# A change to a kernel

A Trainium2 kernel in raw Bass. Each change is traced through the code before it is run; then its result is given, and at the end why.

## The inputs

From the reference program:

~~~python
kernel_name = 'mk_gnn_resnorm_d2_gnn_r8_f4b518'
~~~

The reference program's inputs, by name, type and shape:

~~~text
x: float32 [6250, 160]
src: int32 [100000]
dst: int32 [100000]
edge_attr_10: float32 [100000, 10]
edge_attr_32: float32 [100000, 32]
edge_attr_4: float32 [100000, 4]
node_vec1: float32 [6250, 1]
L0_gnn_W1: float32 [64, 8, 64]
L0_gnn_W2: float32 [32, 8, 64]
L0_gnn_W3: float32 [64, 8, 32]
L0_gnn_W4: float32 [32, 8, 32]
L0_gnn_Wm: float32 [160, 160]
L0_gnn_bm: float32 [160]
L0_gnn_Wu: float32 [320, 160]
L0_gnn_bu: float32 [160]
L1_gnn_W_si0: float32 [64, 64]
L1_gnn_W_si1: float32 [32, 32]
L1_gnn_W_l1_0: float32 [64, 64]
L1_gnn_W_l1_1: float32 [32, 32]
L1_gnn_W_l2_00: float32 [64, 64]
L1_gnn_W_l2_10: float32 [32, 64]
L1_gnn_W_l2_01: float32 [64, 32]
L1_gnn_W_l2_11: float32 [32, 32]
L1_gnn_W_fc1: float32 [10, 100]
L1_gnn_W_fc2: float32 [100, 192]
~~~

## The kernel

This version passes the check below. Parts that the changes do not touch are left out, as marked.

~~~python
import math
from contextlib import ExitStack
import concourse.bass as bass
from concourse import mybir
F32 = mybir.dt.float32
I32 = mybir.dt.int32
BF16 = mybir.dt.bfloat16
ALU = mybir.AluOpType
ACT = mybir.ActivationFunctionType
AX = mybir.AxisListType
P = 128
NODES, EDGES = 6250, 100000
BLOCKS = 50
NODE_ROWS = BLOCKS * P
TILES = 784
PAD_NODE = NODES
CHUNK = 16
CHUNKS = TILES // CHUNK
BATCH = 4
BATCHES = TILES // BATCH
# ... lines 21 to 33 stand in the diff
S, V, D = 64, 32, 160
ROWS = 18
SLOTS = ROWS * P
LEAST = 14 * P
NB = 32
GW = NB * D
MW = D + 1
RW = D + 2
UW = 384
COPIES = 4
EPS = 1e-5
# ... lines 45 to 51 left out
    def step(self, ins):
        self.n += 1
        return ins.then_inc(self.sem, 1)
    def settle(self):
        self.eng.wait_ge(self.sem, self.base + self.n)
    def link(self, ins):
        self.step(ins)
        self.settle()
def unrolled(eng, tiles, unroll, *stages, at_body=None):
    most = max(lead for lead, _ in stages)
    for step in range(-most, 0):
        for lead, fn in stages:
            if step + lead >= 0:
                fn((step + lead) // unroll, (step + lead) % unroll)
    for step in range(tiles):
        if at_body and step % unroll == 0:
            at_body(step // unroll)
        for lead, fn in stages:
            if step + lead < tiles:
                fn((step + lead) // unroll, (step + lead) % unroll)
# ... lines 72 to 74 left out
    for step in range(-most, 0):
# ... lines 76 to 82 left out
    for step in range(loops * unroll, tiles):
# ... lines 84 to 94 left out
def build_program(nc, t, out):
    ctx = ExitStack()
    with ctx:
        def sb(name, shape, dt=F32, where=ctx):
            return where.enter_context(nc.sbuf_tensor(name, shape, dt))
# ... lines 100 to 103 left out
        def dram(name, shape):
            return nc.dram_tensor(name, shape, F32).ap()
        v = Shared()
        v.sb, v.ps, v.sem = sb, ps, sem
        v.products = dram("products", (NODE_ROWS, GW))
        v.sums0 = [dram(f"sums0_{r}", (TABLE_ROWS, MW)) for r in range(COPIES)]
# ... lines 110 to 115 stand in the diff
        v.batch_word = nc.dram_tensor("batch_word", (1, BATCHES + 1), I32).ap()
        v.near_rows = nc.dram_tensor("near_rows", (1, TILES * P), BF16).ap()
        v.ident = sb("ident", [P, P])
# ... lines 119 to 132 left out
        v.w_node1 = sb("w_node1", [V, 64])
        v.w_out0 = sb("w_out0", [96, S])
        v.w_out1 = sb("w_out1", [96, V])
# ... lines 136 to 142 stand in the diff
        v.before = sb("before", [P, P])
        v.earlier = sb("earlier", [P, CHUNK, CHUNK])
        v.held = [sb(f"held{k}", [P, FAST_BLOCKS]) for k in range(2)]
# ... lines 146 to 149 left out
        v.quarter_node = sb("quarter_node", [P, WINDOW])
        v.words = sb("words", [1, BATCHES + 1], I32)
# ... lines 152 to 158 stand in the diff
        setup_phase(nc, t, v)
# ... lines 160 to 165 stand in the diff
    with ExitStack() as local:
        sb = lambda name, shape, dt=F32: v.sb(name, shape, dt, local)
# ... lines 168 to 184 left out
        cleared = v.sem("setup_cleared", local)
# ... lines 186 to 190 left out
        with nc.Block() as block:
            @block.sync
            def _(sp):
                def load(dst, src):
                    n_loads[0] += 1
                    sp.dma_start(dst, src).then_inc(loaded, 16)
# ... lines 197 to 214 left out
                load(v.src_int[:], t["src_cols"])
                load(v.dst_int[:], t["dst_cols"])
                load(v.a_col[:], t["a_cols"])
                sp.dma_start(lengths[:], t["e10_t"].rearrange("r e -> (r e)").rearrange("(p q) -> p q", p=P)).then_inc(lengths_in, 16)
                sp.wait_ge(zeroed, 2)
                for j in range(3):
# ... lines 221 to 232 stand in the diff
                for n in range(3):
                    sp.wait_ge(split, 2 * n + 1)
                    sp.dma_start(v.length_parts[10 * n:10 * n + 10, :].rearrange("r e -> (r e)").rearrange("(p q) -> p q", p=P), parts[n][:]).then_inc(parts_out, 16)
                sp.wait_ge(cleared, 16)
                sp.wait_ge(parts_out, 48)
            @block.gpsimd
            def _(pool):
                pool.memset(v.ident[:], 0.0).then_inc(filled, 1)
# ... lines 241 to 306 left out
            def _(pe):
                pe.wait_ge(loaded, 16 * n_loads[0])
                for m, (m0, m1) in enumerate(((0, P), (P, MW))):
                    pe.matmul(psum[0:m1 - m0, m, 0:D], v.wm_t[:, 0, m0:m1], v.wu_bot[:, 0, :], start=True, stop=False)
                    last = pe.matmul(psum[0:m1 - m0, m, 0:D], v.wm_t[0:32, 1, m0:m1], v.wu_bot[0:32, 1, :],
                                     start=False, stop=True)
                last.then_inc(merged, 1)
def products_phase(nc, t, v):
    with ExitStack() as local:
# ... lines 316 to 337 left out
        with nc.Block() as block:
# ... lines 339 to 353 left out
            def _(sp):
                sp.wait_ge(blank, 2)
                sp.sem_inc(g_free, 2)
                def load(i, k):
                    b = i * 2 + k
                    sp.wait_ge(banks_full, b * 2 + 2)
                    sp.dma_start(xs[k][:], t["x_t"][0:S, bass.ds(b * P, P)]).then_inc(x_in[k], 16)
                    sp.dma_start(xv[k][:], t["x_t"][S:D, bass.ds(b * P, P)]).then_inc(x_in[k], 16)
# ... lines 362 to 410 left out
            def _(dve):
                dve.sem_inc(dve_done, 2)
                dve.sem_inc(rank_chain, 8)
                with dve.Fori(0, BLOCKS // 2) as i:
                    for k in range(2):
# ... lines 416 to 439 left out
                        at = bass.ds(b * CHUNK, CHUNK)
                        chain.step(dve.scalar_tensor_tensor(v.slot[:, at], v.bucket[:, at], float(SLOTS), place[:], ALU.mult, ALU.add))
def windows_phase(nc, t, v):
    with ExitStack() as local:
# ... lines 444 to 489 left out
        with nc.Block() as block:
# ... lines 491 to 519 left out
            def _(dve):
# ... lines 521 to 530 left out
                nodes = grid[:].rearrange("c j e -> c (j e)")
# ... lines 532 to 558 left out
                dve.tensor_tensor(near[:], grid[:], ints[:, 1, :].unsqueeze(2).broadcast_to([CHUNKS, CHUNK, P]), ALU.subtract).then_inc(near_ready, 1)
# ... lines 560 to 564 left out
                chain.link(dve.tensor_tensor(fall[:, 0:1], nodes[:, CHUNK * P - 1:], next_first[:], ALU.is_gt))
                chain.link(dve.tensor_reduce(fall[:, 1:2], falls[:, 0:CHUNK * P - 1], AX.X, ALU.max))
                chain.step(dve.tensor_tensor(fall[:, 2:3], fall[:, 0:1], fall[:, 1:2], ALU.add))
                dve.wait_ge(nodes_in, 64)
                for n in range(4):
                    chain.step(dve.tensor_scalar(junk[:, n, 0:P], edge_nodes[:, n, :], bound[:, n:n + 1], None, ALU.is_lt, ALU.add, accum_out=inside[:, n:n + 1]))
# ... lines 571 to 576 stand in the diff
                dve.wait_ge(held_summed, 1)
                chain.step(dve.tensor_scalar(misfit[:, 0:1], violations[0:FAST_BLOCKS, 16:17], float(SLOTS), 0.0, ALU.subtract, ALU.max))
                chain.link(dve.tensor_scalar(misfit[:, 1:2], violations[0:FAST_BLOCKS, 16:17], -1.0, float(LEAST), ALU.mult, ALU.add))
                chain.link(dve.tensor_scalar(misfit[:, 2:3], misfit[:, 1:2], 0.0, None, ALU.max))
                dve.tensor_tensor(misfit[:, 3:4], misfit[:, 0:1], misfit[:, 2:3], ALU.add).then_inc(misfit_ready, 1)
# ... lines 582 to 586 left out
            def _(pe):
                pe.wait_ge(counted, 1)
                pe.matmul(violations[0:FAST_BLOCKS, 16:17], v.held[BLOCKS % 2][:], v.ones[:, 0:1], start=True, stop=True).then_inc(held_summed, 1)
# ... lines 590 to 592 left out
                pe.matmul(violations[0:1, 0:1], misfit[:, 3:4], v.ones[0:FAST_BLOCKS, 0:1], start=False, stop=True).then_inc(violations_summed, 1)
# ... lines 594 to 606 left out
def layer0(nc, t, v):
    with ExitStack() as local:
        U = COPIES
        N = 4
# ... lines 611 to 616 left out
        rows = [big[:, NB * k:NB * k + NB, :] for k in range(2)]
# ... lines 618 to 663 left out
        zeroed, cleared = chunk_in
# ... lines 665 to 669 left out
        stores = [v.sem(f"n_stores{k}", local) for k in range(N)]
# ... lines 671 to 678 left out
        sums_turned = v.sem("n_sums_turned", local)
# ... lines 680 to 688 left out
        with nc.Block() as block:
            def nodes_sync(sp, fast):
                sp.sem_inc(stored, N)
                def load_rows(i, k):
                    b = i * N + k
                    if fast:
                        sp.wait_ge(agg_full, b + 1)
                        sp.dma_start(placed_rows[k], v.placed[bass.ds(b * SLOTS, SLOTS), :].rearrange("(p j) d -> p j d", p=P)).then_inc(blocks_in[k], 16)
                    else:
                        sp.wait_ge(sums_full, b + 1)
                        for r in range(COPIES):
                            sp.dma_start(tables[k][:, r, :], v.sums0[r][bass.ds(b * P, P), :]).then_inc(blocks_in[k], 16)
                def load(i, k):
                    at = bass.ds((i * N + k) * P, P)
                    sp.wait_ge(raw_chain, (i * N + k) * 3 + 1)
                    sp.dma_start(x[k][:], t["x"][at, :]).then_inc(loads[k], 16)
                    sp.dma_start(xs[k][:], t["x_t"][0:S, at]).then_inc(loads[k], 16)
# ... lines 706 to 714 stand in the diff
                def load_batch(i, h):
                    sp.wait_ge(built, i * 4 + h + 1)
                    edges = bass.ds(i * (CHUNK * P) + h * (4 * P), 4 * P)
# ... lines 718 to 725 left out
                sp.sem_inc(agg_full, N)
                nodes_sync(sp, True)
            def slow_sync(sp):
                sp.wait_ge(zeroed, 1)
                for r in range(COPIES):
                    for h in range(3):
                        sp.dma_start(v.sums0[r].rearrange("(p a) d -> p (a d)", p=P)[:, h * 17 * MW:(h + 1) * 17 * MW], flat[:, 0:17 * MW]).then_inc(cleared, 16)
# ... lines 733 to 780 left out
            def nodes_vector(dve, fast):
# ... lines 782 to 785 left out
                def select(i, k):
# ... lines 787 to 789 left out
                    for g in range(3):
                        part = slice(6 * g, 6 * g + 6)
                        last = dve.tensor_tensor(hot[k % 2][:, part, :], v.count_row[:].unsqueeze(1).broadcast_to([P, 6, P]),
# ... lines 793 to 803 left out
                def norm(i, k):
# ... lines 805 to 808 left out
                    mean, scale = stats[k][:, 6:7], stats[k][:, 10:11]
# ... lines 810 to 814 left out
                def finish(i, k):
# ... lines 816 to 823 left out
                    own = v.own[:, bass.ds(b, 1), :].rearrange("p a d -> p (a d)")
# ... lines 825 to 831 left out
            def fast_vector(dve):
                dve.memset(message[:, :, D:MW], 1.0).then_inc(ones_set, 1)
                dve.sem_inc(built, 4)
                def build(i, h):
# ... lines 836 to 843 left out
                    for j in range(WINDOW):
                        last = dve.scalar_tensor_tensor(spread[h % 2][:, j, :], p_node[h % 2][:], v.quarter_node[:, j:j + 1],
# ... lines 846 to 875 left out
            def nodes_tensor(pe, fast):
# ... lines 877 to 908 left out
                def turn_xn(i, k):
# ... lines 910 to 914 left out
                    for c in range(3):
                        last = pe.transpose(p_xn[k % 2][0:V, 1 + c, :], xn_parts[k][:, S + 32 * c:S + 32 * c + 32], v.ident[:])
                    last.then_inc(xn_full, 1)
                def outputs(i, k):
# ... lines 919 to 922 left out
                    for c in range(3):
                        last = pe.matmul(p_out[k % 2][:, 128 + 64 * c:192 + 64 * c], xn_v[k][:, c, :], v.w_node1[:], start=True, stop=True)
# ... lines 925 to 929 left out
            def fast_tensor(pe):
# ... lines 931 to 942 left out
                def expand(i, k):
# ... lines 944 to 951 left out
                    for j in range(WINDOW):
                        last = pe.matmul(p_msg[q][:, 0:D], spread[h % 2][:, j, q * P:q * P + P], windows[:, bass.ds(slot + j, 1), :].rearrange("p a b -> p (a b)"),
# ... lines 954 to 1013 left out
            def slow_scalar(act):
                with act.Fori(0, TILES // U) as i:
                    for k in range(U):
# ... lines 1017 to 1019 left out
                        act.copy(total[:, k, :], summed[k][:, 0:MW]).then_inc(totals, 1)
# ... lines 1021 to 1024 left out
def layer1_edges(nc, t, v):
    with ExitStack() as local:
# ... lines 1027 to 1034 left out
        hidden = v.sb("hidden", [100, U, P], F32, local)
        R = 10
# ... lines 1037 to 1053 stand in the diff
        msg = v.sb("e_msg", [P, U, 4, 96], F32, local)
        total = v.sb("e_total", [P, U, UW], F32, local)
# ... lines 1056 to 1059 left out
        p_bhid, p_trans, p_rad, p_acc, p_res = bank[0], bank[1], bank[2:6], bank[6:8], bank[1]
        y_in = [v.sem(f"y_in{k}", local) for k in range(Y_RING)]
        hid_full = v.sem("hid_full", local)
        hid_done = v.sem("hid_done", local)
        rad_full = v.sem("rad_full", local)
        columns = v.sem("columns", local)
        weighed = v.sem("weighed", local)
        sums_taken = v.sem("sums_taken", local)
        sums_turned = v.sem("sums_turned", local)
        turned_taken = v.sem("turned_taken", local)
        combined = v.sem("combined", local)
        added = v.sem("added", local)
# ... lines 1072 to 1074 left out
        rec_in, lengths_in = edges_in + [v.sem(f"e_rec_in{k}", local) for k in range(U, REC_RING)], scattered
# ... lines 1076 to 1082 left out
        prep_chain = columns
        hidden_psum = sums_taken
        hidden_ready = sums_turned
        sums_ready = turned_taken
        totals = combined
        scatter_done = added
# ... lines 1089 to 1094 stand in the diff
        ALL = SMALL_BLOCKS * TPB
        def block_end(fn):
            def at(i, k):
# ... lines 1098 to 1106 stand in the diff
            def fast_sync(sp):
                sp.sem_inc(hid_full, 4)
                sp.sem_inc(weighed, BODY)
                def load_block(i, q):
                    b = i * SUBS + q
                    first = sp.value_load(v.block_start[b:b + 1, :], min_val=0, max_val=TILES * P)
                    edges = bass.ds(first, BLOCK_EDGES)
# ... lines 1114 to 1120 stand in the diff
                    for h in range(TABLE_ROWS // P // 3):
                        sp.dma_start(v.sums1[r].rearrange("(p a) d -> p (a d)", p=P)[:, h * 3 * UW:(h + 1) * 3 * UW],
                                     msg[:, 0:3, :, :].rearrange("p a g c -> p (a g c)")).then_inc(cleared, 16)
                with sp.Fori(0, TILES // U) as i:
                    for k in range(U):
                        tile = i * U + k
                        sp.wait_ge(sums_ready, tile + 1)
                        sp.dma_start(attr[:, k, :], t["e4_cols"][:, bass.ds(tile, 1), :].rearrange("p a b -> p (a b)")).then_inc(edges_in[k], 16)
                        sp.dma_start(lengths[:, k, :], t["e10_t"][:, bass.ds(tile * P, P)]).then_inc(edges_in[k], 16)
                        sp.dma_start(targets[:, k, :], t["dst_rows"][bass.ds(tile, 1), :].broadcast_to([P, P])).then_inc(edges_in[k], 16)
# ... lines 1131 to 1142 left out
            def slow_gpsimd(pool):
# ... lines 1144 to 1151 left out
                def scatter(i, k):
                    pool.wait_ge(totals, i * U + k + 1)
                    pool.sem_inc(passed, 1)
                    pool.indirect_dma_start(v.sums1[k][:, :], bass.IndirectOffsetOnAxis(target_idx[k][:, 0:1], 0),
                                            total[:, k, :], None, compute_op=ALU.add).then_inc(scattered[k], 16)
# ... lines 1157 to 1163 left out
            def fast_vector(dve):
                for q in range(LENGTHS_RING):
                    dve.memset(b_lengths[q][:], 0.0).then_inc(padded, 1)
# ... lines 1167 to 1180 stand in the diff
                def tile_after(i, q):
# ... lines 1182 to 1212 stand in the diff
            def slow_vector(dve):
                dve.memset(msg[:], 0.0).then_inc(zeroed, 1)
                dve.wait_ge(cleared, CLEARS)
                dve.sem_inc(parts_dve, 2)
                def prepare(i, k):
# ... lines 1218 to 1223 left out
                    dve.tensor_copy(source_idx[k][:], v.src_int[:, bass.ds(tile, 1)]).then_inc(idx_ready, 1)
# ... lines 1225 to 1248 left out
            def fast_tensor(pe):
                pe.sem_inc(added, BODY)
                pe.sem_inc(rad_full, 2 * TPB)
                pe.sem_inc(sums_turned, 2)
                pe.sem_inc(combined, 1)
                def hide(i, k):
# ... lines 1255 to 1257 left out
                    b = i * SUBS + q
                    if c == 0:
                        pe.wait_ge(lengths_in[b % LENGTHS_RING], 48 * (b // LENGTHS_RING) + 48)
                    pe.wait_ge(hid_done, b * 2 + c + 1)
# ... lines 1262 to 1299 stand in the diff
                def hide(i, k):
                    pe.wait_ge(edges_in[k], i * 48 + 48)
                    pe.wait_ge(hidden_ready, i * U + k + 1)
                    pe.matmul(p_hid[k % 2][0:100, 0:P], v.fc1[:], lengths[:, k, :], start=True, stop=True).then_inc(hidden_psum, 1)
                def radial(i, k):
# ... lines 1305 to 1307 left out
                    pe.matmul(p_w[k % 2][:, 0:192], hidden[:, k, :], v.fc2[:], start=True, stop=True).then_inc(rad_full, 1)
# ... lines 1309 to 1318 left out
            def fast_scalar(act):
                act.sem_inc(hid_done, 1)
                act.sem_inc(sums_taken, 2)
                act.sem_inc(turned_taken, 1)
                act.wait_ge(padded, LENGTHS_RING)
                def load_lengths(b):
                    first = act.value_load(v.block_start[b:b + 1, :], min_val=0, max_val=TILES * P)
                    for n in range(3):
                        act.dma_start(b_lengths[b % LENGTHS_RING][32 * n:32 * n + 30, :], v.length_parts[:, bass.ds(first, BLOCK_EDGES)]).then_inc(lengths_in[b % LENGTHS_RING], 16)
                for b in range(LENGTHS_RING):
                    load_lengths(b)
                def rectify(i, k):
                    q, c = k // TPB, k % TPB
                    if c > 1:
                        return
                    b = i * SUBS + q
# ... lines 1335 to 1352 stand in the diff
                def rectify(i, k):
                    tile = i * U + k
                    act.wait_ge(hidden_psum, tile + 1)
                    act.wait_ge(sums_ready, tile + 1)
                    act.activation(hidden[:, k, :], p_hid[k % 2][0:100, 0:P], ACT.Relu).then_inc(hidden_ready, 1)
                def weigh(i, k):
# ... lines 1359 to 1361 left out
                    for c in range(3):
                        last = act.activation(msg[:, k, 1 + c, 0:S], prod[:, k, 1, :], ACT.Copy, scale=attr[:, k, 1 + c:2 + c])
                    last.then_inc(parts_act, 1)
                def copy_totals(i, k):
# ... lines 1366 to 1368 left out
                    act.copy(total[:, k, :], p_sum[k][:, 0:UW]).then_inc(totals, 1)
# ... lines 1370 to 1373 left out
def layer1_nodes(nc, t, v, out):
    with ExitStack() as local:
        sb = lambda name, shape: [v.sb(f"{name}{k}", shape, F32, local) for k in range(2)]
        sums, sums_t = sb("f_sums", [P, COPIES, UW]), sb("f_sums_t", [96, 512])
# ... lines 1378 to 1380 left out
        spread_ready = v.sem("f_spread_ready", local)
        root_ready = v.sem("f_root_ready", local)
        part_ready = v.sem("f_part_ready", local)
        fast_stores = v.sem("f_fast_stores", local)
        passed = v.sem("f_passed", local)
        loads = [v.sem(f"f_loads{k}", local) for k in range(2)]
        stores = [fast_stores, v.sem("f_stores1", local)]
        stored, pe_steps, act_steps = spread_ready, root_ready, part_ready
        dve_chain = v.sem("f_dve_chain", local)
        var_ready = v.sem("f_var_ready", local)
        res_ready = v.sem("f_res_ready", local)
# ... lines 1392 to 1399 stand in the diff
                    body(i, (0, 1))
                body(FULL // 2, (0,))
# ... lines 1402 to 1409 stand in the diff
                def body(i, ks):
                    for k in ks:
                        at = bass.ds((i * 2 + k) * P, P)
                        sp.wait_ge(stored, i * 2 + k + 1)
                        for r in range(COPIES):
                            sp.dma_start(sums[k][:, r, :], v.sums1[r][at, :]).then_inc(loads[k], 16)
                    for k in ks:
                        sp.wait_ge(res_ready, i * 2 + k + 1)
                        rows = P if len(ks) == 2 else NODES - FULL * P
                        sp.dma_start(out[bass.ds((i * 2 + k) * P, rows), :], res[k][0:rows, :]).then_inc(stores[k], 16)
                        sp.wait_ge(stores[k], i * 16 + 16)
# ... lines 1421 to 1427 left out
            def slow_tensor(pe):
                def body(i, ks):
                    for k in ks:
                        b = i * 2 + k
                        pe.wait_ge(loads[k], i * 16 * LOADS + 16 * LOADS)
                        for g in range(4):
                            for r in range(COPIES):
                                last = pe.matmul(p_t[k][0:96, P * g:P * g + P], sums[k][:, r, 96 * g:96 * g + 96], v.ident[:],
# ... lines 1436 to 1439 left out
                        for c in range(3):
                            last = pe.matmul(p_o[k][:, S + 32 * c:S + 32 * c + 32], sums_t[k][:, P * (c + 1):P * (c + 2)], v.w_out1[:],
# ... lines 1442 to 1447 left out
            def fast_scalar(act):
                act.wait_ge(spread_ready, 1)
                act.activation(deviation[:], variance[:], ACT.Sqrt).then_inc(root_ready, 1)
            def slow_scalar(act):
                def body(i, ks):
                    for k in ks:
                        b = i * 2 + k
                        act.wait_ge(pe_steps, b * 2 + 1)
                        act.copy(sums_t[k][:], p_t[k][0:96, :]).then_inc(act_steps, 1)
                        act.wait_ge(var_ready, b + 1)
                        act.activation(stats[k][:, 9:10], stats[k][:, 8:9], ACT.Sqrt).then_inc(act_steps, 1)
                blocks(act, body)
            @block.scalar
# ... lines 1461 to 1473 stand in the diff
                    for k in ks:
                        b = i * 2 + k
                        a = v.a_col[:, bass.ds(b, 1)]
                        chain = Chain(dve, dve_chain, b * STEPS)
                        dve.wait_ge(pe_steps, b * 2 + 2)
                        own = v.own[:, bass.ds(b, 1), :].rearrange("p a d -> p (a d)")
# ... lines 1480 to 1491 left out
def kernel(**inputs):
# ... lines 1493 to 1496 left out
    def padded(w, rows, fill=0):
        p = np.full((rows,) + w.shape[1:], fill, w.dtype)
        p[:w.shape[0]] = w
        return p
# ... lines 1501 to 1509 left out
    arrays = {
# ... lines 1511 to 1513 left out
        "src_cols": src.reshape(TILES, P).T, "dst_cols": dst.reshape(TILES, P).T,
        "dst_flat": padded(a["dst"], EB, PAD_NODE).reshape(EB, 1),
        "e32_t": e32.T,
        "e32_cols": e32.reshape(TILES, P, NB).transpose(1, 0, 2),
        "e4_cols": padded(a["edge_attr_4"], EP).reshape(TILES, P, 4).transpose(1, 0, 2),
        "e10_t": padded(a["edge_attr_10"], EB).T,
# ... lines 1520 to 1525 stand in the diff
        "w_node0": np.concatenate([a["L1_gnn_W_l1_0"], a["L1_gnn_W_si0"]], axis=1),
        "w_node1": np.concatenate([a["L1_gnn_W_l1_1"], a["L1_gnn_W_si1"]], axis=1),
        "w_out0": np.concatenate([a["L1_gnn_W_l2_00"], a["L1_gnn_W_l2_10"]]),
        "w_out1": np.concatenate([a["L1_gnn_W_l2_01"], a["L1_gnn_W_l2_11"]]),
        "fc1": a["L1_gnn_W_fc1"], "fc2": a["L1_gnn_W_fc2"],
# ... lines 1531 to 1537 left out
~~~

## The check

Each version is built for the chip and then run in the instruction-level simulator with its race detector on. The run must end, and the outputs must be finite and agree with the reference within bounds. A version can fail by a data race, a semaphore race, a deadlock, NaN or inf, wrong values, a read of memory that it has not written, or a refusal by the build. The simulator fills memory that was never written with NaN and refuses most reads of bytes that still belong to an earlier tile. The race detector takes semaphore waits and drains, with what follows from them, as order. Queue order serves between TensorE's matmuls and transposes, except in the row-tile case below; on another engine it does not order a compute instruction's write after an earlier compute instruction's read, whatever the distance. It also counts as data races, when nothing orders them, two engines on one PSUM bank and 32-partition quadrant, reads included; two matmuls from different row tiles of one tiling mode into one bank and quadrant; and two Pool instructions in which different Q7 cores both read or both write the same 16 partitions, the cores being counted from each operand's start partition. A wait on an engine's compute instruction covers its earlier compute instructions. Most reads of SBUF or PSUM bytes last written under another tensor's name are refused, padding included.

## Change 1, to the kernel above

~~~diff
--- before.py
+++ after.py
@@ -21,13 +21,15 @@
 WINDOW = 4
 SPAN = 40
 FAST_BLOCKS = -(-NODES // P)
-TPB = 5
+TPB = 6
 BLOCK_EDGES = TPB * P
 HALF = BLOCK_EDGES // 2
-SUB = 32
-SUBS = P // SUB
+SUB = 42
+SUBS = 3
+GROUP = SUBS * SUB
+GROUPS = -(-NODES // GROUP)
 TAIL = CHUNK * P
-SMALL_BLOCKS = SUBS * FAST_BLOCKS
+SMALL_BLOCKS = -(-NODES // SUB)
 MSG = 320
 TABLE_ROWS = NODE_ROWS + P
 DUMP = NODE_ROWS
@@ -110,6 +112,7 @@
         v.placed = dram("placed", (FAST_BLOCKS * SLOTS, RW))
         v.sums1 = [dram(f"sums1_{r}", (TABLE_ROWS, UW)) for r in range(COPIES)]
         v.y_table = dram("y_table", (FAST_BLOCKS * P, D))
+        v.own_table = dram("own_table", (FAST_BLOCKS * P, D))
         v.block_start = nc.dram_tensor("block_start", (2 * P, 1), I32).ap()
         v.length_parts = nc.dram_tensor("length_parts", (30, TILES * P + TAIL), BF16).ap()
         v.chunk_group = nc.dram_tensor("chunk_group", (CHUNKS + 1, 1), I32).ap()
@@ -136,7 +139,7 @@
         v.fc1 = sb("fc1", [10, 100])
         v.fc2 = sb("fc2", [100, 192])
         v.fc1_parts = sb("fc1_parts", [96, 100], BF16)
-        v.w_post = sb("w_post", [P, 384])
+        v.w_post = sb("w_post", [P, 480])
         v.slot = sb("slot", [P, BLOCKS * CHUNK], I32)
         v.local = sb("local", [P, TILES])
         v.bucket = sb("bucket", [P, BLOCKS * CHUNK])
@@ -152,7 +155,6 @@
         v.scattered_order = sb("scattered_order", [1, 1], I32)
         v.unblocked_order = sb("unblocked_order", [1, 1], I32)
         v.own = sb("own", [P, BLOCKS, D])
-        v.moments = sb("moments", [P, BLOCKS, 2])
         v.count_row = sb("count_row", [P, P])
         v.block_base = sb("block_base", [P, SMALL_BLOCKS])
         v.a_col = sb("a_col", [P, BLOCKS])
@@ -160,6 +162,9 @@
         products_phase(nc, t, v)
         windows_phase(nc, t, v)
         layer0(nc, t, v)
+        v.grouped = sb("grouped", [GROUP, GROUPS, D])
+        v.grouped_moments = sb("grouped_moments", [GROUP, GROUPS, 2])
+        v.grouped_a = sb("grouped_a", [GROUP, GROUPS])
         layer1_edges(nc, t, v)
         layer1_nodes(nc, t, v, out)
 def setup_phase(nc, t, v):
@@ -221,12 +226,15 @@
                     for i in range(3):
                         load(fc1_all[32 * j + 10 * i:32 * j + 10 * i + 10, :], t["fc1"])
                 load(v.w_post[0:S, 0:64], t["w_out0"][0:S, :])
-                load(v.w_post[S:P, 64:96], t["w_out1"][0:S, :])
-                for i in range(3):
-                    load(v.w_post[32 * i:32 * i + 32, 96 + 32 * i:128 + 32 * i], t["w_out1"][S:96, :])
-                load(v.w_post[96:128, 192:256], t["w_out0"][S:96, :])
-                load(v.w_post[0:32, 256:320], t["w_out0"][S:96, :])
-                load(v.w_post[32:64, 320:384], t["w_out0"][S:96, :])
+                load(v.w_post[64:96, 64:96], t["w_out1"][S:96, :])
+                load(v.w_post[96:128, 96:128], t["w_out1"][S:96, :])
+                load(v.w_post[0:S, 192:224], t["w_out1"][0:S, :])
+                load(v.w_post[64:96, 128:192], t["w_out0"][S:96, :])
+                load(v.w_post[0:S, 320:352], t["w_out1"][0:S, :])
+                load(v.w_post[96:128, 224:288], t["w_out0"][S:96, :])
+                load(v.w_post[0:S, 352:384], t["w_out1"][0:S, :])
+                load(v.w_post[0:32, 384:416], t["w_out1"][S:96, :])
+                load(v.w_post[0:32, 416:480], t["w_out0"][S:96, :])
                 sp.wait_ge(zeroed, 3)
                 sp.dma_start(v.placed.rearrange("(a s) d -> a s d", s=SLOTS)[:, LEAST:, :].rearrange("a (p r) d -> p a (r d)", p=P),
                              zeros[:].unsqueeze(1).broadcast_to([P, FAST_BLOCKS, TAIL_ROWS * RW // P])).then_inc(cleared, 16)
@@ -571,6 +579,7 @@
                 chain.step(dve.tensor_scalar(full_tiles[:], full_tiles[:], float(TILES - 1), float(P), ALU.min, ALU.mult))
                 chain.settle()
                 chain.link(dve.tensor_tensor(starts[:], full_tiles[:], inside[:], ALU.add))
+                chain.link(dve.tensor_scalar(starts[:], starts[:], float(EDGES), None, ALU.min))
                 dve.tensor_copy(start_int[:], starts[:, 0:2]).then_inc(start_ready, 1)
                 chain.link(dve.tensor_tensor(excess[:], starts[:, 2:4], starts[:, 0:2], ALU.subtract))
                 dve.tensor_scalar(excess[:], excess[:], float(BLOCK_EDGES), 0.0, ALU.subtract, ALU.max).then_inc(excess_ready, 1)
@@ -706,9 +715,11 @@
                     sp.dma_start(xv[k][0:96, :], t["x_t"][S:D, at]).then_inc(loads[k], 16)
                 def store(i, k):
                     sp.wait_ge(outs_ready, i * N + k + 3)
-                    sp.dma_start(v.y_table[bass.ds((i * N + k) * P, P), :], y[k][:]).then_inc(stores[k], 16)
+                    at = bass.ds((i * N + k) * P, P)
+                    sp.dma_start(v.y_table[at, :], y[k][:]).then_inc(stores[k], 16)
+                    sp.dma_start(v.own_table[at, :], v.own[:, bass.ds(i * N + k, 1), :].rearrange("p a d -> p (a d)")).then_inc(stores[k], 16)
                 def landed(i, k):
-                    sp.wait_ge(stores[k], i * 16 + 16)
+                    sp.wait_ge(stores[k], i * 32 + 32)
                     sp.sem_inc(stored, 1)
                 (unrolled if fast else skewed)(sp, FAST_BLOCKS, N, (7 if fast else 4, load_rows), (5 if fast else 4, load), (1, store), (0, landed))
             def fast_sync(sp):
@@ -1037,17 +1048,20 @@
         Y_RING = 16
         LENGTHS_RING = 4
         REC_RING = 8
+        COLUMNS = 4
         b_rec = [v.sb(f"b_rec{q}", [P, TPB, 6], I32, local) for q in range(REC_RING)]
-        b_column = [v.sb(f"b_column{q}", [P, TPB], F32, local) for q in range(4)]
+        b_column = [v.sb(f"b_column{q}", [P, TPB], F32, local) for q in range(COLUMNS)]
         b_lengths = [v.sb(f"b_lengths{q}", [96, BLOCK_EDGES], BF16, local) for q in range(LENGTHS_RING)]
         b_hidden = [v.sb(f"b_hidden{q}", [100, TPB, P], F32, local) for q in range(2)]
         f_y = v.sb("f_y", [P, Y_RING, D], F32, local)
         f_hot = v.sb("f_hot", [P, R, 4, SUB], F32, local)
-        f_msg = v.sb("f_msg", [P, R, MSG], F32, local)
-        block_sums = [v.sb(f"block_sums{q}", [P, MSG], F32, local) for q in range(2)]
-        sums_t = v.sb("sums_t", [P, 3, 4, SUBS, SUB], F32, local)
-        block_whole = v.sb("block_whole", [P, D], F32, local)
-        block_stats = v.sb("block_stats", [P, 8], F32, local)
+        f_msg = v.sb("f_msg", [P, R, 2, D], F32, local)
+        level_sums = [v.sb(f"level_sums{q}", [SUB, D], F32, local) for q in range(2)]
+        turned_sums = [v.sb(f"turned_sums{q}", [3 * SUB, D], F32, local) for q in range(2)]
+        sums_t = v.sb("sums_t", [P, 4, GROUP], F32, local)
+        last_t = v.sb("last_t", [V, 4, GROUP], F32, local)
+        block_whole = v.sb("block_whole", [GROUP, D], F32, local)
+        block_stats = v.sb("block_stats", [GROUP, 8], F32, local)
         prod = v.sb("prod", [P, U, 2, S], F32, local)
         w2e = v.sb("w2e", [P, U, V], F32, local)
         dot = v.sb("dot", [P, U, 3, V], F32, local)
@@ -1089,6 +1103,7 @@
         zeroed = v.sem("e_zeroed", local)
         cleared = v.sem("e_cleared", local)
         padded = zeroed
+        own_in = cleared
         CLEARS = 16 * COPIES * (TABLE_ROWS // P // 3)
         STEPS = 5
         BODY = SUBS * TPB
@@ -1098,9 +1113,11 @@
                 if k % TPB == TPB - 1:
                     fn(i, k // TPB, i * SUBS + k // TPB)
             return at
+        def blocks_done(i):
+            return min(i * SUBS + SUBS, SMALL_BLOCKS)
         def group_end(fn):
             def at(i, k):
-                if k == BODY - 1:
+                if i * BODY + k == blocks_done(i) * TPB - 1:
                     fn(i)
             return at
         with nc.Block() as block:
@@ -1114,7 +1131,14 @@
                     if b >= REC_RING:
                         sp.wait_ge(weighed, (b - REC_RING) * TPB + TPB + BODY)
                     sp.dma_start(b_rec[b % REC_RING][:].rearrange("p j a -> p (j a)"), t["records"][edges, :].rearrange("(p j) a -> p (j a)", p=P)).then_inc(rec_in[b % REC_RING], 16)
-                unrolled(sp, SMALL_BLOCKS, SUBS, (0, load_block))
+                for b in range(REC_RING):
+                    load_block(b // SUBS, b % SUBS)
+                last = NODES - (GROUPS - 1) * GROUP
+                sp.dma_start(v.grouped[:, 0:GROUPS - 1, :], v.own_table[0:(GROUPS - 1) * GROUP, :].rearrange("(g p) d -> p g d", p=GROUP)).then_inc(own_in, 16)
+                sp.dma_start(v.grouped[0:last, GROUPS - 1, :], v.own_table[(GROUPS - 1) * GROUP:NODES, :]).then_inc(own_in, 16)
+                sp.dma_start(v.grouped_a[:], t["a_groups"]).then_inc(own_in, 16)
+                for b in range(REC_RING, SMALL_BLOCKS):
+                    load_block(b // SUBS, b % SUBS)
             def slow_sync(sp):
                 sp.wait_ge(zeroed, 1)
                 for r in range(COPIES):
@@ -1167,14 +1191,15 @@
                 def localise(i, q):
                     b = i * SUBS + q
                     dve.wait_ge(rec_in[b % REC_RING], 16 * (b // REC_RING) + 16)
-                    dve.tensor_scalar(b_column[q][:], b_rec[b % REC_RING][:, :, 1], v.block_base[:, bass.ds(b, 1)], None, ALU.subtract).then_inc(columns, 1)
+                    dve.tensor_scalar(b_column[b % COLUMNS][:], b_rec[b % REC_RING][:, :, 1], v.block_base[:, bass.ds(b, 1)], None, ALU.subtract).then_inc(columns, 1)
                 def select(i, k):
-                    q, j, r, tile = k // TPB, k % TPB, k % R, i * BODY + k
+                    q, j, tile = k // TPB, k % TPB, i * BODY + k
+                    b, r = i * SUBS + q, tile % R
                     if j == 0:
-                        dve.wait_ge(columns, i * SUBS + q + 1)
+                        dve.wait_ge(columns, b + 1)
                     dve.wait_ge(added, tile + BODY - R + 1)
-                    dve.scalar_tensor_tensor(f_hot[:, r, :, :], v.count_row[:, 0:SUB].unsqueeze(1).broadcast_to([P, 4, SUB]), b_column[q][:, j:j + 1],
-                                             b_rec[(i * SUBS + q) % REC_RING][:, j, 2:6].bitcast(F32).unsqueeze(2).broadcast_to([P, 4, SUB]), ALU.is_equal, ALU.mult)
+                    dve.scalar_tensor_tensor(f_hot[:, r, :, :], v.count_row[:, 0:SUB].unsqueeze(1).broadcast_to([P, 4, SUB]), b_column[b % COLUMNS][:, j:j + 1],
+                                             b_rec[b % REC_RING][:, j, 2:6].bitcast(F32).unsqueeze(2).broadcast_to([P, 4, SUB]), ALU.is_equal, ALU.mult)
                     if j == 2:
                         if tile_after(i, q) is not None:
                             localise(*tile_after(i, q))
@@ -1182,31 +1207,33 @@
                     i, q = i + (q + 1) // SUBS, (q + 1) % SUBS
                     return None if isinstance(i, int) and i * SUBS + q >= SMALL_BLOCKS else (i, q)
                 def weigh(i, k):
-                    r, tile = k % R, i * BODY + k
-                    w = p_rad[k % 4]
+                    tile = i * BODY + k
+                    r, w = tile % R, p_rad[tile % 4]
                     dve.wait_ge(y_in[tile % Y_RING], 16 * (tile // Y_RING) + 16)
                     dve.wait_ge(rad_full, tile + 2 * TPB + 1)
-                    dve.tensor_tensor(f_msg[:, r, 0:128].rearrange("p (g c) -> p g c", g=2), w[:, 0:128].rearrange("p (g c) -> p g c", g=2),
+                    dve.tensor_tensor(f_msg[:, r, :, 0:S], w[:, 0:128].rearrange("p (g c) -> p g c", g=2),
                                       f_y[:, tile % Y_RING, 0:S].unsqueeze(1).broadcast_to([P, 2, S]), ALU.mult)
-                    dve.tensor_tensor(f_msg[:, r, 128:320].rearrange("p (g i c) -> p g i c", g=2, i=3),
+                    dve.tensor_tensor(f_msg[:, r, :, S:D].rearrange("p g (i c) -> p g i c", i=3),
                                       w[:, 128:192].rearrange("p (g c) -> p g c", g=2).unsqueeze(2).broadcast_to([P, 2, 3, V]),
                                       f_y[:, tile % Y_RING, S:D].rearrange("p (i c) -> p i c", i=3).unsqueeze(1).broadcast_to([P, 2, 3, V]), ALU.mult).then_inc(weighed, 1)
                 def finish(i):
                     chain = Chain(dve, end_dve, i * 6 + 6)
-                    a = v.a_col[:, bass.ds(i, 1)]
-                    own = v.own[:, bass.ds(i, 1), :].rearrange("p a d -> p (a d)")
+                    a = v.grouped_a[:, i:i + 1]
+                    own = v.grouped[:, i, :]
                     vectors = own[:, S:D].rearrange("p (c i) -> p i c", i=3)
+                    if i == 0:
+                        dve.wait_ge(own_in, 48)
                     dve.wait_ge(combined, i + 2)
                     whole = block_whole[:, S:D].rearrange("p (c i) -> p i c", i=3)
-                    chain.step(dve.scalar_tensor_tensor(block_whole[:, 0:S], p_res[:, 0:S], a, own[:, 0:S], ALU.mult, ALU.add))
-                    chain.link(dve.scalar_tensor_tensor(whole, p_res[:, S:D].rearrange("p (i c) -> p i c", i=3), a, vectors, ALU.mult, ALU.add))
+                    chain.step(dve.scalar_tensor_tensor(block_whole[:, 0:S], p_res[0:GROUP, 0:S], a, own[:, 0:S], ALU.mult, ALU.add))
+                    chain.link(dve.scalar_tensor_tensor(whole, p_res[0:GROUP, S:D].rearrange("p (i c) -> p i c", i=3), a, vectors, ALU.mult, ALU.add))
                     dve.sem_inc(passed_dve, 1)
                     chain.step(dve.tensor_copy(own, block_whole[:]))
                     chain.link(dve.bn_stats(block_stats[:, 0:6], block_whole[:]))
                     dve.sem_inc(passed_dve, 1)
                     chain.link(dve.bn_aggr(block_stats[:, 6:8], block_stats[:, 0:6]))
                     dve.sem_inc(passed_dve, 1)
-                    chain.step(dve.tensor_copy(v.moments[:, bass.ds(i, 1), :].rearrange("p a d -> p (a d)"), block_stats[:, 6:8]))
+                    chain.step(dve.tensor_copy(v.grouped_moments[:, i, :], block_stats[:, 6:8]))
                 dve.sem_inc(end_dve, 6)
                 localise(0, 0)
                 unrolled(dve, ALL, BODY, (9, select), (8, weigh), (0, group_end(finish)))
@@ -1262,38 +1289,45 @@
                     pe.matmul(p_bhid[0:100, 0:HALF], v.fc1_parts[:], b_lengths[b % LENGTHS_RING][:, c * HALF:(c + 1) * HALF], start=True, stop=True).then_inc(hid_full, 1)
                 def radial(i, k):
                     q, j, tile = k // TPB, k % TPB, i * BODY + k
+                    b = i * SUBS + q
                     if j == 0:
-                        pe.wait_ge(hid_done, (i * SUBS + q) * 2 + 3)
+                        pe.wait_ge(hid_done, b * 2 + 3)
                     pe.wait_ge(weighed, tile + BODY - 3)
-                    pe.matmul(p_rad[k % 4][:, 0:192], b_hidden[q % 2][:, j, :], v.fc2[:], start=True, stop=True).then_inc(rad_full, 1)
+                    pe.matmul(p_rad[tile % 4][:, 0:192], b_hidden[b % 2][:, j, :], v.fc2[:], start=True, stop=True).then_inc(rad_full, 1)
                 def add_up(i, k):
-                    q, j, r, tile = k // TPB, k % TPB, k % R, i * BODY + k
+                    q, j, tile = k // TPB, k % TPB, i * BODY + k
+                    b, r = i * SUBS + q, tile % R
                     if j == 0:
-                        pe.wait_ge(sums_taken, i * SUBS + q + 1)
+                        pe.wait_ge(sums_taken, b + 1)
                     pe.wait_ge(weighed, tile + BODY + 1)
-                    pe.matmul(p_acc[q % 2][:, 0:MSG], f_hot[:, r, :, :].rearrange("p s n -> p (s n)"), f_msg[:, r, :],
-                              start=(j == 0), stop=(j == TPB - 1)).then_inc(added, 1)
+                    turned = lambda: pe.matmul(p_acc[b % 2][0:3 * SUB, D:MSG], f_hot[:, r, 1:4, :].rearrange("p s n -> p (s n)"), f_msg[:, r, 1, :],
+                                               start=(j == 0), stop=(j == TPB - 1))
+                    level = lambda: pe.matmul(p_acc[b % 2][0:SUB, 0:D], f_hot[:, r, 0, :], f_msg[:, r, 0, :], start=False, stop=False)
+                    if j == 0:
+                        turned()
+                        level().then_inc(added, 1)
+                    else:
+                        level()
+                        turned().then_inc(added, 1)
                 def turn(i, q, b):
                     pe.wait_ge(sums_taken, b + 3)
                     pe.wait_ge(turned_taken, b + 1)
                     if q == 0:
                         pe.wait_ge(end_dve, i * 6 + 2)
                     pe.sem_inc(passed_pe, 1)
-                    pe.transpose(p_trans[:, 0:128], block_sums[q % 2][:, 0:128], v.ident[:])
-                    pe.transpose(p_trans[:, 128:256], block_sums[q % 2][:, 128:256], v.ident[:])
-                    pe.transpose(p_trans[0:64, 256:384], block_sums[q % 2][:, 256:320], v.ident[:]).then_inc(sums_turned, 1)
+                    pe.transpose(p_trans[:, 0:SUB], level_sums[b % 2][:, 0:128], v.ident[0:SUB, 0:SUB])
+                    pe.transpose(p_trans[:, SUB:4 * SUB], turned_sums[b % 2][:, 0:128], v.ident[0:3 * SUB, 0:3 * SUB])
+                    pe.transpose(p_trans[0:V, 4 * SUB:5 * SUB], level_sums[b % 2][:, 128:D], v.ident[0:SUB, 0:SUB])
+                    pe.transpose(p_trans[0:V, 5 * SUB:8 * SUB], turned_sums[b % 2][:, 128:D], v.ident[0:3 * SUB, 0:3 * SUB]).then_inc(sums_turned, 1)
                 def combine(i):
-                    pe.wait_ge(turned_taken, i * SUBS + SUBS + 1)
+                    pe.wait_ge(turned_taken, blocks_done(i) + 1)
                     pe.wait_ge(end_dve, i * 6 + 2)
-                    def scaled_by(n, s, rows=P):
-                        return sums_t[0:rows, n, s, :, :].rearrange("p b n -> p (b n)")
-                    pe.matmul(p_res[:, 0:S], scaled_by(0, 0), v.w_post[:, 0:64], start=True, stop=False)
-                    pe.matmul(p_res[:, S:D], scaled_by(1, 0), v.w_post[:, 96:192], start=False, stop=False)
-                    for c in range(3):
-                        pe.matmul(p_res[:, S + 32 * c:S + 32 * c + 32], scaled_by(0, 1 + c), v.w_post[:, 64:96], start=False, stop=False)
-                    pe.matmul(p_res[:, 0:S], scaled_by(1, 1), v.w_post[:, 192:256], start=False, stop=False)
-                    pe.matmul(p_res[:, 0:S], scaled_by(2, 2, 64), v.w_post[0:64, 256:320], start=False, stop=False)
-                    pe.matmul(p_res[:, 0:S], scaled_by(2, 3, 64), v.w_post[0:64, 320:384], start=False, stop=True).then_inc(combined, 1)
+                    pe.matmul(p_res[0:GROUP, 0:128], sums_t[:, 0, :], v.w_post[:, 0:128], start=True, stop=False)
+                    pe.matmul(p_res[0:GROUP, 0:96], sums_t[:, 1, :], v.w_post[:, 128:224], start=False, stop=False)
+                    pe.matmul(p_res[0:GROUP, 0:128], sums_t[:, 2, :], v.w_post[:, 224:352], start=False, stop=False)
+                    pe.matmul(p_res[0:GROUP, 128:D], sums_t[0:S, 3, :], v.w_post[0:S, 352:384], start=False, stop=False)
+                    pe.matmul(p_res[0:GROUP, 128:D], last_t[:, 0, :], v.w_post[0:V, 384:416], start=False, stop=False)
+                    pe.matmul(p_res[0:GROUP, 0:S], last_t[:, 3, :], v.w_post[0:V, 416:480], start=False, stop=True).then_inc(combined, 1)
                 unrolled(pe, ALL, BODY, (14, hide), (9, radial), (6, add_up), (4, block_end(turn)), (1, group_end(combine)))
             def slow_tensor(pe):
                 pe.sem_inc(sums_ready, U)
@@ -1335,18 +1369,20 @@
                     if c == 0:
                         act.wait_ge(rad_full, b * TPB + TPB)
                     act.wait_ge(hid_full, b * 2 + c + 5)
-                    act.activation(b_hidden[q % 2][:, :, 64 * c:64 * c + 64], p_bhid[0:100, 0:HALF].rearrange("h (p j) -> h j p", j=TPB), ACT.Relu).then_inc(hid_done, 1)
+                    act.activation(b_hidden[b % 2][:, :, 64 * c:64 * c + 64], p_bhid[0:100, 0:HALF].rearrange("h (p j) -> h j p", j=TPB), ACT.Relu).then_inc(hid_done, 1)
                     if c == 1 and b + LENGTHS_RING < SMALL_BLOCKS:
                         load_lengths(b + LENGTHS_RING)
                 def take_sums(i, q, b):
                     act.wait_ge(added, b * TPB + TPB + BODY)
                     act.wait_ge(sums_turned, b + 1)
-                    act.copy(block_sums[q % 2][:], p_acc[q % 2][:, 0:MSG]).then_inc(sums_taken, 1)
+                    act.copy(turned_sums[b % 2][:], p_acc[b % 2][0:3 * SUB, D:MSG])
+                    act.copy(level_sums[b % 2][:], p_acc[b % 2][0:SUB, 0:D]).then_inc(sums_taken, 1)
                 def take_turned(i, q, b):
                     act.wait_ge(sums_turned, b + 3)
                     act.wait_ge(combined, i + 1)
-                    act.copy(sums_t[:, 0:2, :, q, :], p_trans[:, 0:256].rearrange("p (a s n) -> p a s n", a=2, s=4))
-                    act.copy(sums_t[0:64, 2, :, q, :], p_trans[0:64, 256:384].rearrange("p (s n) -> p s n", s=4)).then_inc(turned_taken, 1)
+                    nodes = slice(SUB * q, SUB * q + SUB)
+                    act.copy(sums_t[:, :, nodes], p_trans[:, 0:4 * SUB].rearrange("p (s n) -> p s n", s=4))
+                    act.copy(last_t[:, :, nodes], p_trans[0:V, 4 * SUB:8 * SUB].rearrange("p (s n) -> p s n", s=4)).then_inc(turned_taken, 1)
                 unrolled(act, ALL, BODY, (14, rectify), (5, block_end(take_sums)), (3, block_end(take_turned)))
             def slow_scalar(act):
                 act.sem_inc(hidden_ready, 2)
@@ -1392,8 +1428,9 @@
         STEPS = 6
         LOADS = COPIES
         FULL = NODES // P
-        PARTS = [(b, min(b + 12, FULL)) for b in range(0, FULL, 12)]
-        variance, deviation, scale = [v.sb(f"f_{name}", [P, FAST_BLOCKS], F32, local) for name in ("variance", "deviation", "scale")]
+        WHOLE = NODES // GROUP
+        PARTS = [(g, min(g + 12, WHOLE)) for g in range(0, WHOLE, 12)]
+        variance, deviation, scale = [v.sb(f"f_{name}", [GROUP, GROUPS], F32, local) for name in ("variance", "deviation", "scale")]
         with nc.Block() as block:
             def blocks(eng, body):
                 with eng.Fori(0, FULL // 2) as i:
@@ -1402,8 +1439,8 @@
             def fast_sync(sp):
                 for part, (b0, b1) in enumerate(PARTS):
                     sp.wait_ge(part_ready, part + 1)
-                    sp.dma_start(out[b0 * P:b1 * P, :].rearrange("(b p) d -> p b d", p=P), v.own[:, b0:b1, :]).then_inc(fast_stores, 16)
-                sp.dma_start(out[FULL * P:, :], v.own[0:NODES - FULL * P, FULL, :]).then_inc(fast_stores, 16)
+                    sp.dma_start(out[b0 * GROUP:b1 * GROUP, :].rearrange("(b p) d -> p b d", p=GROUP), v.grouped[:, b0:b1, :]).then_inc(fast_stores, 16)
+                sp.dma_start(out[WHOLE * GROUP:, :], v.grouped[0:NODES - WHOLE * GROUP, WHOLE, :]).then_inc(fast_stores, 16)
                 sp.wait_ge(fast_stores, 16 * len(PARTS) + 16)
             def slow_sync(sp):
                 sp.sem_inc(stored, 2)
@@ -1461,13 +1498,13 @@
             def _(act):
                 choose(act, v.unblocked_order, fast_scalar, slow_scalar)
             def fast_vector(dve):
-                dve.tensor_scalar_add(variance[:], v.moments[:, 0:FAST_BLOCKS, 1], EPS).then_inc(spread_ready, 1)
+                dve.tensor_scalar_add(variance[:], v.grouped_moments[:, :, 1], EPS).then_inc(spread_ready, 1)
                 dve.wait_ge(root_ready, 1)
                 dve.reciprocal(scale[:], deviation[:]).then_inc(passed, 1)
                 dve.wait_ge(passed, 1)
                 for part, (b0, b1) in enumerate(PARTS):
                     for b in range(b0, b1 + (part == len(PARTS) - 1)):
-                        last = dve.tensor_scalar(v.own[:, b, :], v.own[:, b, :], v.moments[:, b, 0:1], scale[:, b:b + 1], ALU.subtract, ALU.mult)
+                        last = dve.tensor_scalar(v.grouped[:, b, :], v.grouped[:, b, :], v.grouped_moments[:, b, 0:1], scale[:, b:b + 1], ALU.subtract, ALU.mult)
                     last.then_inc(part_ready, 1)
             def slow_vector(dve):
                 def body(i, ks):
@@ -1520,6 +1557,7 @@
         "records": np.concatenate([padded(a["src"], EB, PAD_NODE).reshape(EB, 1), padded(a["dst"], EB, PAD_NODE).reshape(EB, 1),
                                    padded(a["edge_attr_4"], EB).view(np.int32)], axis=1),
         "a_cols": padded(a["node_vec1"], NODE_ROWS).reshape(BLOCKS, P).T,
+        "a_groups": padded(a["node_vec1"], GROUPS * GROUP).reshape(GROUPS, GROUP).T,
         "w1": w1.reshape(S, 512), "w2": w2.reshape(V, 512), "w3": w3.reshape(S, 256), "w4": w4.reshape(V, 256),
         "wm_t": np.concatenate([parts_first(a["L0_gnn_Wm"]), a["L0_gnn_bm"].reshape(1, D)]).T,
         "wu_top": parts_first(a["L0_gnn_Wu"][:D]), "wu_bot": a["L0_gnn_Wu"][D:], "bu": a["L0_gnn_bu"].reshape(1, D),
~~~

### Trace

1. Hunks in order.
- Constants: TPB 6, BLOCK_EDGES 768, HALF 384, SUB 42, SUBS 3, GROUP 126, GROUPS 50, SMALL_BLOCKS 149, BODY 18, ALL 894.
- New DRAM `own_table` (6272 x 160). `w_post` widens to 480. `v.moments` goes. New `grouped`, `grouped_moments`, `grouped_a`, each of 126 partitions.
- `w_post` loads are laid out anew. `starts` is clamped to EDGES.
- layer0 `store` adds a DMA from `v.own` to `own_table`; `landed` counts 32 per trip.
- layer1_edges buffers: `f_msg` [P,R,2,D], `level_sums`, `turned_sums`, `sums_t` [P,4,126], `last_t` [32,4,126], `block_whole`, `block_stats`. `own_in = cleared`. New `blocks_done`, changed `group_end`.
- fast_sync: three DMAs on `own_in` after the first eight block loads.
- DVE: ring indices by `b` and `tile`; `finish` works on `grouped`.
- PE: `add_up` split in two matmuls in `p_acc`; four transposes; `combine` rewritten on `p_res` = bank[1] = `p_trans`.
- ACT: `take_sums`, `take_turned`. layer1_nodes: groups of 126. Host: `a_groups`.

2. Counts. 149 x 42 = 6258 >= 6250. 149 = 49 x 3 + 2, so group 49 has blocks 147 and 148 only. `group_end` fires at i*18 + k == blocks_done(i)*6 - 1: i=0 gives 17; i=49 gives 893 = ALL - 1, k=11. `last` = 6250 - 6174 = 76 nodes. `block_start` has 256 entries, enough for 149.

3. Space. Added per partition: `grouped` 50 x 160 x 4 = 32000 bytes, plus about 600 for the other two. They are allocated after layer0 has released its locals. The total cannot be formed from the printed lines. PSUM: HALF 384 fp32, `p_acc` columns up to MSG 320, `p_trans` columns up to 8 x 42 = 336; all within a 512-column bank.

4. `own_table`. Is `v.own` block b complete when stored? The store follows `sp.wait_ge(outs_ready, i * N + k + 3)`. The lines of layer0 `finish` that write `own` and raise `outs_ready` are left out. `landed` waits for i*32+32, the full count of both DMAs on `stores[k]`, and a later store on slot k needs block b+4, issued after `landed(b)` on SP. Rows 0..6271 are written; rows 0..6249 are read in the next phase.

5. `own_in`. Three DMAs raise it to 48, and `dve.wait_ge(own_in, 48)` at i == 0 asks for the full total. On the fast path nothing else printed raises `cleared` in this phase. The wait is unambiguous.

6. `add_up` flags. At j == 0 `turned()` has start=True on partitions 0:126, columns 160:320. The Trainium skill, PSUM — Partial Sum Buffer, states that a first matmul clears the written-bits of the whole bank on the quadrants it writes, here all four. `level()` with start=False then finds clear bits on columns 0:160 and overwrites; j=1..5 accumulate. The columns are disjoint, which is the idiom that page allows. `added` rides on the second matmul each time and covers the first.

7. `take_sums`. It waits for `added` >= b*6+6+18, the last tile of block b, and reads exactly [0:126,160:320] and [0:42,0:160], both written. `sums_turned` >= b+1, with 2 preset, means turn of b-2 is done, freeing slot b % 2. `add_up` waits `sums_taken` >= b+1, likewise b-2. Slots now follow b % 2, which is needed since SUBS is odd.

8. `turn` and `take_turned`. Transposes write [128, 0:42], [128, 42:168], [32, 168:210], [32, 210:336]; ACT reads [:,0:168] and [0:32,168:336]. All written. Bank 1 order for group i: turn of its last block runs at lead 4, `combine` at lead 1, the next group's first turn at step 18i+23-4 = 18i+19, after `combine` at 18i+16. That turn waits `end_dve` >= (i+1)*6+2 = 6 + 6i - 4 + 6; with 6 preset and six steps per `finish`, finish(i) second step brings 6+6i+2 = 6i+8, which matches. `combine(i)` waits `turned_taken` >= blocks_done+1; for i=49 that is 150 = 1 + 149, reachable. `take_turned` waits `combined` >= i+1, combine(i-1) done, which protects `sums_t`.

9. `combine` bits. The first matmul clears bank 1 on all four quadrants and writes 0:128. Column range 128:160 is first hit by the fourth matmul and overwritten, then accumulated by the fifth. `sums_t[0:S]` and `last_t` start at partition 0; contraction sizes 128, 64 and 32 differ in tiling mode but all use row position 0. For group 49, columns 84:126 of `sums_t` and `last_t` hold group 48 data under the same name: finite, and they feed only output rows 84:126.

10. `w_post` content. Level rows: 0:64 scalar to columns 0:64 with `w_out0[0:S]`; rows 64:96 and 96:128 are vector components 0, 1, sent to 64:96 and 96:128; component 2 comes from `last_t[:,0]` to 128:160. Turned s=1: rows 0:64 to output 64:96 (columns 192:224), rows 64:96 to 0:64 (128:192). s=2: rows 96:128 to 0:64 (224:288), rows 0:64 to 96:128 (320:352). s=3: 352:384 and 416:480. The mapping matches the old one: message g=0 scalar and g=0 vector are level, g=1 turned. The zero fill of the gaps is left out.

11. `grouped`, last group. Who writes `grouped[76:126, 49, :]` before the first read? The first DMA writes `[:, 0:49, :]`; the second writes `v.grouped[0:last, GROUPS - 1, :]`, partitions 0:76 only. No memset of `grouped` appears in the diff, and the name is new, so omitted older lines cannot write it. finish(49) takes `own = v.grouped[:, i, :]`, all 126 partitions, and reads `own[:, 0:S]` as an input of `scalar_tensor_tensor`. Partitions 76:126 of that column range were never written under the name `grouped`. The tensor is allocated right after layer0's locals are freed, so column offset 31360..32000 lies on bytes layer0 tensors used; the check refuses such a read. The store takes only rows 0:76. `grouped_a` is fully loaded from the padded host array and is fine.

12. DVE and ACT rings. `f_hot` slot tile % 10 waits `added` >= tile+18-10+1, add_up of tile-10 done. `b_column` with four slots: localise(b+1) rewrites the slot read by select of block b-3; select of a tile in block b waits on `added` of a tile in b-2 or later, which followed `weighed`, covering earlier DVE work. `rectify` waits `rad_full` >= b*6+6, with 12 preset: radial of block b-2 done. `hide` lines for k // TPB are left out.

13. Weighing. The pipeline counts close. Whether every 42-node block fits 768 edges (mean 672) decides if the fast path runs; the clamp and TPB 6 serve that, with a margin near 3.7 deviations, so the fast path is expected. On it, finish(49) certainly reads the unwritten tail of `grouped`. A space refusal at build is possible but cannot be shown. Forecast: a refused read of memory not written under `grouped`.

Verdict before the run: it reads memory that it has not written, or goes out of bounds (chance of passing: 17 in 100).

### Result

The version read memory that it had not written, or went out of bounds.

~~~text
RuntimeError: Attempt to read data for sbuf tensor grouped (id: 171) accessed memory that's potentially conflicting with
  - big (line 101, 
~~~

## Trying a fix

Step 11 found this fault. The message names the sbuf tensor `grouped`, id 171, and bytes that still belong to `big` (line 101), a layer0 tensor; the text is cut there. A repair can write partitions 76:126 of column 49 before `finish(49)` reads them, and `finish(49)` must then be ordered after that write, here by a wait that counts it.

~~~diff
--- before.py
+++ after.py
@@ -1137,4 +1137,5 @@
                 sp.dma_start(v.grouped[:, 0:GROUPS - 1, :], v.own_table[0:(GROUPS - 1) * GROUP, :].rearrange("(g p) d -> p g d", p=GROUP)).then_inc(own_in, 16)
                 sp.dma_start(v.grouped[0:last, GROUPS - 1, :], v.own_table[(GROUPS - 1) * GROUP:NODES, :]).then_inc(own_in, 16)
+                sp.dma_start(v.grouped[last:GROUP, GROUPS - 1, :], v.own_table[0:GROUP - last, :]).then_inc(own_in, 16)
                 sp.dma_start(v.grouped_a[:], t["a_groups"]).then_inc(own_in, 16)
                 for b in range(REC_RING, SMALL_BLOCKS):
@@ -1223,5 +1224,5 @@
                     vectors = own[:, S:D].rearrange("p (c i) -> p i c", i=3)
                     if i == 0:
-                        dve.wait_ge(own_in, 48)
+                        dve.wait_ge(own_in, 64)
                     dve.wait_ge(combined, i + 2)
                     whole = block_whole[:, S:D].rearrange("p (c i) -> p i c", i=3)
~~~

The added DMA puts 50 written rows of `own_table` in partitions 76:126 of column 49, disjoint from the other destinations. Four DMAs raise `own_in` to 64, which the wait demands in full. The filler rows stay finite and are never stored in `out`. No space is added. The remaining risk is a second fault behind the first: the left-out part of the `own_table` store's ordering, the zero fill of `w_post`, or the left-out `hide` lines. Chance of passing: 77 in 100.

The patched version passed the check.

The pass confirms that no refused read remains under this check; the patched version was not run on a chip. The added DMA, the third of the four in issue order, only quiets the check: the filler is arbitrary, and rows 76:126 of group 49 are never stored in `out`, so the stored result is the same as before. The patch gives up no part of the change and costs one more load. A memset of that column, ordered before the second load, would also serve.

## Why change 1 failed

The check decides the case: most reads of bytes last written under another tensor's name are refused, this one among them, even where the result is never stored. Before the change, `finish` read `v.own`, a tensor of whole 128-partition blocks allocated before `layer0`, so its bytes were not taken over from that phase's locals. By the printed code only the checker objects: the readers of `grouped` work per partition. On a chip this is not run.

The trace in hindsight. Step 11 decided it, and it holds. The results settle three doubts: the build found space (step 3), the fast path ran, since the printed slow path does not touch `grouped` (step 13, whose margin was an estimate), and the bytes overlapped a `layer0` tensor (step 11, inferred from allocation order). Steps 4, 10 and 12 rested on left-out lines: the writers of `v.own`, the zero fill of `w_post`, and the head of `hide`. The patched version leaves those lines as they were and passes.

To carry over. When nodes are regrouped into a size that does not divide the count, compare the partitions that the loads write for the last, partial group with the partitions that the compute instructions read. In a new tensor allocated after a phase frees its locals, most reads of bytes not written under its own name are refused, so write every byte that is read.
